# Gated channel cross-attention, shared gated FFN and top-two routed experts

A Trainium2 kernel in raw Bass, and a series of changes to it. Each change is traced through the code, then its result is given.

The kernel walks four batches of four 128-row tiles. For each batch it projects queries and keys, forms a softmax, mixes `x` with it, adds the gated result and normalises. It then runs a shared gated FFN in three chunks and a router, scatters rows to DRAM regions for the routed experts, and adds their weighted products back. Most products are three matmuls over a high and a low half: ScalarE makes most high halves, from PSUM or SBUF, while VectorE and GpSimd make the low halves. Each engine runs its own program, and PSUM is used as eight fixed banks. Named semaphores that count upward, plus DMA semaphores in steps of 16, are the only order between engines and DMA queues.

## The inputs

The reference program's inputs, by name, type and shape:

~~~text
x: float32 [4, 512, 512]
ctx_1024: float32 [4, 512, 256]
g_xattn: float32 [1]
g_ffn: float32 [1]
L0_xattn_Wq: float32 [128, 256]
L0_xattn_bq: float32 [128]
L0_xattn_Wk: float32 [128, 256]
L0_xattn_bk: float32 [128]
L0_ffn_router_w: float32 [8, 512]
L0_ffn_shared_gate: float32 [352, 512]
L0_ffn_shared_up: float32 [352, 512]
L0_ffn_shared_down: float32 [512, 352]
L0_ffn_w_gate: float32 [8, 352, 512]
L0_ffn_w_up: float32 [8, 352, 512]
L0_ffn_w_down: float32 [8, 512, 352]
~~~

## The kernel

This version passes the check below. Parts that the changes do not touch are left out, as marked.

~~~python
from contextlib import ExitStack
import concourse.bass as bass
from concourse import mybir
ALU = mybir.AluOpType
ACT = mybir.ActivationFunctionType
AX = mybir.AxisListType
F32 = mybir.dt.float32
F32R = mybir.dt.float32r
BF16 = mybir.dt.bfloat16
U32 = mybir.dt.uint32
P = 128
EPS = 1e-5
TAKEN = 1e30
TOP = 2
def at_least(eng, sem, n):
    if n > 0:
        eng.wait_ge(sem, n)
def gated_block(nc, x, xT, ctxT, small, wqk, sguT, sdT, wguT, wdT, out):
    NB, L, N = x.shape
    C = ctxT.shape[1]
    D = wqk.shape[3]
    E = wguT.shape[0]
    I = sdT.shape[0]
    LT, NT, CT = L // P, N // P, C // P
    KI = [P, P, I - 2 * P]
    IT = len(KI)
    TT = NB * LT
    TOK = TT * P
    ROW = N // 2 + 2
    DST, WT = N // 2, N // 2 + 1
    GU = 2 * I + E
    REG = P + TOK
    NE = (TOK * TOP + (P - 1) * E) // P
    SLOTS = 4
    NQ = (NE + 2) // SLOTS + 1
    SEG = NB * E
    SETTLED = [(TOK * TOP * (b + 1) // NB + (P - 1) * E) // P for b in range(NB)]
    last_b = NB - 1
    LATE = 1 << 15
    assert E * REG + P <= LATE
    HOT = 6
    ORDER = [IT - 1] + list(range(IT - 1))
    Z_BANK = [2, 3, 4, 5]
    DOWN_BANK = [6, 7, 0, 1]
    LAST_K = IT - 1
    Z_AT = [25, 33]
    ADD_AT = 24
    xg = nc.dram_tensor("xg", (E * REG + P, ROW), U32, kind="Internal").ap()
    z = nc.dram_tensor("z", (TOP * TOK + NE * P, N), BF16, kind="Internal").ap()
    with ExitStack() as ctx:
        def sb(name, shape, dt=F32):
            return ctx.enter_context(nc.sbuf_tensor(name, shape, dt))
        def sem(name):
            return ctx.enter_context(nc.semaphore(name))
        bank = [ctx.enter_context(nc.psum_tensor(f"bank{i}", [P, 512], F32)) for i in range(8)]
# ... lines 56 to 111 left out
        KP = NT // 2
# ... lines 113 to 170 left out
        xtb = xt[:].rearrange("p s r -> p (s r)").bitcast(BF16).rearrange("p (s r) -> p s r", s=SLOTS)
        lnb_rows = [v[:].rearrange("p j r -> p (j r)").bitcast(BF16).rearrange("p (j r) -> p j r", j=LT)[:, :, 0:N] for v in lnb]
        def wgu(k, e, lo, n):
            return wgu_lo[:, k, e, lo:lo + n] if k < KP else wgu_hi[:, k - KP, e, lo:lo + n]
        s = {n: sem(n) for n in (
            "ctx_in ctx0a_in ctx0b_in ctx1_in w_in small_in sgu_in sd_in wgu_in wgu2_in wd_in const gates split_hi split_lo "
            "stat1 rstd1 stat2 var2 rstd2 coef ln2 proj qhi0 qhi qlo0 qlo t2 lnThi lnTlo xThi xTlo probT probTlo eng nmax expd rden prb prb0 tp "
            "xmm x1 base lgcopy lgT lgshift rexp pick order weight rank place placed scat scat_end all_rows late rowsb rowsb2 sgate sup sigd hid hhi hlo dm shared "
            "packed xT_in padrows padout tabs spread cxt xev cgu csig ch ct cev cy yev dchain pchain hot zsum first_in comb outd").split()}
        s_xl = [sem(f"xt_in{i}") for i in range(SLOTS)]
        s_yd = [sem(f"y_out{i}") for i in range(SLOTS)]
        s_z = [sem(f"z_in{b}") for b in range(last_b)]
        s_zl = [sem(f"z_last_in{h}") for h in range(2)]
        X_IN = [sem(f"x_in{b}") for b in range(NB)]
        def sup_at(b, c):
            return {(last_b, 0): IT * last_b, (last_b - 1, 2): IT * last_b + 1}.get((b, c), IT * b + c + 1)
        def gate_bank(b, c):
            if b == last_b:
                return bank[2 if c == 1 else 0]
            return bank[{1: 0, 2: 2}.get(c, 2 if b else 3)]
        def up_bank(b, c):
            if (b, c) == (0, 0):
                return bank[2]
            return bank[1 if c == 1 or (b == last_b - 1 and c == 2) else 3]
        def down_bank(b, j):
            return bank[DOWN_BANK[j] if b == last_b else 6 + j % 2]
        def lnT(b):
            return (probT_hi, probT_lo) if b == last_b else (lnT_hi, lnT_lo)
        def logit_bank(b):
            return bank[{last_b: 4, last_b - 1: 1}.get(b, 7)]
        told_at = bank[5][:, 2 * P:2 * P + 3 * NE].rearrange("p (k u) -> p k u", k=3)
        def rank_bank(b):
            return bank[{last_b: 5, last_b - 1: 0}.get(b, 6)]
        QK_BANK = 0
        def energy_bank(b, j):
            if b == last_b:
                return bank[j % 2]
            return bank[((4, 5, 6, 7), (2, 3, 4, 5), (2, 3, 0, 1))[b][j]]
        def ln2_bank(b, j):
            return bank[(6, 7, 2, 3)[j]] if b == 0 else turn_bank(False, j)
        turn_bank = lambda first, j: bank[2 + j if first else 4 + j % 2]
        hot = wgu_lo[:, 0, 0, 0:512]
        CONSTS = 22 + 2 * SLOTS - 1
        block = ctx.enter_context(nc.Block())
        @block.sync
        def _(sp):
            def load_x(b):
                sp.dma_start(acc[:, LT * b:LT * (b + 1), :], x[b].rearrange("(j p) n -> p j n", p=P)).then_inc(X_IN[b], 16)
            def load_ctx(b):
                dst, done = (cx1, "ctx1_in") if b == 1 else (cx, "ctx_in")
                sp.dma_start(dst[:], ctxT[b].rearrange("(k p) l -> p k l", p=P)).then_inc(s[done], 16)
            def load_xT(b):
                sp.dma_start(xT_raw[:], xT[b].rearrange("(k p) l -> p k l", p=P)).then_inc(s["xT_in"], 16)
            for k, done in enumerate(("ctx0a_in", "ctx0b_in")):
                sp.dma_start(cx[:, k, :], ctxT[0, k * P:(k + 1) * P, :]).then_inc(s[done], 16)
            load_xT(0)
            load_ctx(1)
            load_x(0)
            sp.dma_start(sgu_raw[:], sguT.rearrange("(k p) i -> p k i", p=P)).then_inc(s["sgu_in"], 16)
            for k in range(IT):
                sp.dma_start(sd_raw[0:KI[k], k, :], sdT[k * P:k * P + KI[k], :]).then_inc(s["sd_in"], 16)
            sp.wait_ge(s["proj"], 2)
            load_ctx(2)
            sp.wait_ge(s["padrows"], 1)
            for e in range(E + 1):
                sp.dma_start(xg[e * REG:e * REG + P, :], padr[:]).then_inc(s["padout"], 16)
            for b in range(1, NB):
                if b == 2:
                    sp.wait_ge(s["proj"], 6)
                    load_ctx(3)
                sp.wait_ge(s["xThi"], b)
                sp.wait_ge(s["xTlo"], b)
                load_xT(b)
                load_x(b)
            sp.wait_ge(s["padout"], 16 * (E + 1))
            sp.wait_ge(s["scat"], 16 * TOP * LT * last_b)
            sp.wait_ge(s["rowsb"], NB)
            sp.wait_ge(s["rowsb2"], NB)
            sp.wait_ge(s["t2"], TT)
            sp.wait_ge(s["late"], 1)
            def tile_word(u):
                both = sp.value_load(late_i[0:1, u:u + 1], min_val=LATE, max_val=3 * LATE - 1)
                return both, nc.s_assert_within(both % LATE, 0, E * REG, skip_runtime_bounds_check_because="a row of xg by the table")
            def load_tile(u):
                sp.wait_ge(s["xev"], u - SLOTS + 1)
                _, row = tile_word(u)
                sp.dma_start(xt[:, u % SLOTS, :], xg[bass.ds(row, P), :]).then_inc(s_xl[u % SLOTS], 16)
# ... lines 258 to 263 left out
            def products_out(n):
                for r in range(SLOTS):
                    sp.wait_ge(s_yd[r], 16 * len(range(r, n, SLOTS)))
            def load_z(b):
                products_out(SETTLED[b])
                for c in range(TOP):
                    sp.dma_start(z_of[b][:, c], zt[c, :, LT * b:LT * (b + 1)]).then_inc(s_z[b], 16)
            def store(t):
                sp.wait_ge(s["comb"], t + 1)
                sp.dma_start(out[t * P:(t + 1) * P, :], acc[:, t, :]).then_inc(s["outd"], 16)
# ... lines 274 to 295 left out
        def _(pool):
# ... lines 297 to 306 left out
            def iota(t, pattern, base, mult=0):
                nc.gpsimd.iota(t, pattern, base=base, channel_multiplier=mult,
                               allow_small_or_imprecise_dtypes=True).then_inc(s["const"], 1)
# ... lines 310 to 331 left out
            def link(ins):
                chain[0] += 1
                ins.then_inc(s["pchain"], 1)
                pool.wait_ge(s["pchain"], chain[0])
            def gate(c):
                return tg[:, c:c + 1].to_broadcast([P, LT])
            def factor1(b):
                pool.wait_ge(s["stat1"], LT * (b + 1))
                link(nc.gpsimd.tensor_scalar(ve[0][:], mv[0][:, :, 1], EPS, None, ALU.add))
                link(nc.gpsimd.tensor_tensor(rs[0][:], ve[0][:], half[:], ALU.pow))
                nc.gpsimd.tensor_tensor(rs[0][:], rs[0][:], gate(0), ALU.mult).then_inc(s["rstd1"], 1)
            def factors2(b):
                pool.wait_ge(s["var2"], b + 1)
                nc.gpsimd.tensor_tensor(rs[1][:], ve[1][:], half[:], ALU.pow).then_inc(s["rstd2"], 1)
                pool.wait_ge(s["rstd2"], b + 1)
                if b:
                    pool.wait_ge(s["base"], LT * b)
                link(nc.gpsimd.tensor_tensor(grow[:], rs[1][:], gate(1), ALU.mult))
                link(nc.gpsimd.tensor_tensor(grow[:], grow[:], ones[:, 0:LT], ALU.add))
                link(nc.gpsimd.tensor_tensor(drop[:], rs[1][:], gate(2), ALU.mult))
                nc.gpsimd.tensor_tensor(drop[:], drop[:], mv[1][:, :, 0], ALU.mult).then_inc(s["coef"], 1)
            def x_low(b):
                pool.wait_ge(s["xThi"], b + 1)
                at_least(pool, s["xmm"], LT * b)
                nc.gpsimd.tensor_tensor(xT_lo[:], xT_raw[:], xT_hi[:].bitcast(F32), ALU.subtract).then_inc(s["xTlo"], 1)
            pool.wait_ge(s["xT_in"], 16)
            nc.gpsimd.tensor_copy(xT_hi[:], xT_raw[:]).then_inc(s["xThi"], 1)
            x_low(0)
            pool.wait_ge(s["gates"], 2)
            factor1(0)
            pool.wait_ge(s["split_hi"], 1)
            nc.gpsimd.tensor_tensor(sgu_lo[:], sgu_raw[:], sgu_hi[:].bitcast(F32), ALU.subtract).then_inc(s["split_lo"], 1)
            for k in range(KP):
                pool.dma_start(wgu_lo[:, k], wguT[:, k * P:(k + 1) * P, :].rearrange("e p i -> p e i")).then_inc(s["wgu_in"], 16)
            def down_low():
                for k in range(IT):
                    pool.wait_ge(s["split_hi"], 2 + k)
                    nc.gpsimd.tensor_tensor(sd_lo[0:KI[k], k, :], sd_raw[0:KI[k], k, :], sd_hi[0:KI[k], k, :].bitcast(F32),
                                            ALU.subtract).then_inc(s["split_lo"], 1)
            def hidden_low(b, c):
                n = IT * b + c
                m = KI[ORDER[c]]
                pool.wait_ge(s["hhi"], n + 1)
                nc.gpsimd.tensor_tensor(hT_lo[0:m, ORDER[c], :], sig[0:m, n % 2, :], hT_hi[0:m, ORDER[c], :].bitcast(F32),
                                        ALU.subtract).then_inc(s["hlo"], 1)
            def scatter(b, c):
                pool.wait_ge(s["order"], TOP * (b + 1))
# ... lines 379 to 381 left out
                for j in range(LT):
                    nc.gpsimd.indirect_dma_start(
                        out=xg, out_offset=bass.IndirectOffsetOnAxis(ap=slot[:, c, j:j + 1], axis=0),
                        in_=lnb[c][:, j, :], in_offset=None).then_inc(s["scat" if b < last_b else "scat_end"], 16)
            def rows_copy(b):
                pool.wait_ge(s["ln2"], LT * (b + 1))
                if b:
                    pool.wait_ge(s["scat"], 16 * TOP * LT * b)
                nc.gpsimd.tensor_copy(lnb_rows[0], lnr2[:]).then_inc(s["rowsb"], 1)
            for b in range(last_b - 1):
# ... lines 392 to 395 left out
                if b == 0:
                    down_low()
                    pool.wait_ge(s["padout"], 16 * (E + 1))
                if b == 0:
                    pool.wait_ge(s["placed"], TOP)
                x_low(b + 1)
                if b == 0:
                    factor1(1)
                hidden_low(b, 0)
                hidden_low(b, 1)
                scatter(b, 0)
                hidden_low(b, 2)
                scatter(b, 1)
            b = last_b - 1
            factors2(b)
            factor1(last_b)
            x_low(last_b)
            rows_copy(b)
            pool.wait_ge(s["xTlo"], NB)
            pool.wait_ge(s["eng"], TT)
            pool.wait_ge(s["tp"], TT)
            for k in range(KP, NT):
                pool.dma_start(wgu_hi[:, k - KP], wguT[:, k * P:(k + 1) * P, :].rearrange("e p i -> p e i")).then_inc(s["wgu2_in"], 16)
# ... lines 419 to 429 left out
            def send(u, r):
                pool.wait_ge(s["yev"], u + 1)
                nc.gpsimd.indirect_dma_start(
                    out=z, out_offset=bass.IndirectOffsetOnAxis(ap=dest[:, u:u + 1], axis=0),
                    in_=ysb[:, r, :], in_offset=None).then_inc(s_yd[r], 16)
# ... lines 435 to 437 left out
        def _(pe):
            def turn(src, dst):
                for k in range(NT):
                    mm = pe.transpose(dst[:, k * P:(k + 1) * P], src[:, k * P:(k + 1) * P], ident[:])
                return mm
            def three(dst, a_hi, a_lo, b_hi, b_lo, first, last_):
                pe.matmul(dst, a_lo, b_hi, start=first, stop=False)
                pe.matmul(dst, a_hi, b_lo, start=False, stop=False)
                return pe.matmul(dst, a_hi, b_hi, start=False, stop=last_)
            def project(b, n, ks=range(CT)):
                if ks[0] == 0:
                    if b == 1:
                        pe.wait_ge(s["ctx1_in"], 16)
                        pe.wait_ge(s["qlo"], 2)
                    else:
                        pe.wait_ge(s["ctx_in"], 16 * (b - 1))
                        pe.wait_ge(*((s["qlo"], 4) if b == 2 else (s["expd"], LT * b)))
                for k in ks:
                    mm = pe.matmul(bank[QK_BANK + n][:, :], wqk_sb[:, k, n, :], (cx1 if b == 1 else cx)[:, k, :], start=(k == 0), stop=(k == CT - 1))
                if ks[-1] == CT - 1:
                    mm.then_inc(s["proj"], 1)
            def project_first():
                pe.wait_ge(s["w_in"], 16)
                for k, done in enumerate(("ctx0a_in", "ctx0b_in")):
                    pe.wait_ge(s[done], 16)
                    for n in (1, 0):
                        mm = pe.matmul(bank[QK_BANK + n][:, :], wqk_sb[:, k, n, :], cx[:, k, :], start=(k == 0), stop=(k == CT - 1))
                        if k == CT - 1:
                            mm.then_inc(s["proj"], 1)
            def energy(b, j):
                pe.wait_ge(s["qlo"], 2 * (b + 1))
                if b == 2:
                    pe.wait_ge(s["hid"], IT * (b - 1))
                elif b == last_b and j < 2:
                    pe.wait_ge(s["hid"], IT * (b - 2) + 2)
                elif b == last_b:
                    pe.wait_ge(s["expd"], LT * b + j - 1)
                tok = slice(j * P, (j + 1) * P)
                three(energy_bank(b, j)[:, :], q_hi[:, tok], q_lo[:, tok], k_hi[:], k_lo[:], True, True).then_inc(s["eng"], 1)
            def turn_prob(b, j):
                if b or j == 0:
                    pe.wait_ge(s["prb"], LT * (b - 1) + j + 2 if b else 1)
                else:
                    pe.wait_ge(s["prb0"], j)
                if b and j >= 2:
                    pe.wait_ge(s["probTlo"], LT * b + j - 1)
                elif b:
                    pe.wait_ge(s["lnTlo"], LT * (b - 1) + j + 3)
                turn(prob[:, j], turn_bank(b == 0, j)).then_inc(s["tp"], 1)
            def mix(b, rows=range(LT)):
                pe.wait_ge(s["probT"], LT * (b + 1))
                pe.wait_ge(s["xTlo"], b + 1)
                for j in rows:
                    if j >= 2:
                        pe.wait_ge(s["x1"], LT * b + j - 1)
                    elif b == last_b:
                        pe.wait_ge(s["shared"], LT * (b - 2) + j + 3)
                    elif b:
                        pe.wait_ge(s["place"], b)
                    dst, tok = bank[6 + j % 2][:, :], slice(j * P, (j + 1) * P)
                    if j == 0:
                        for k in range(NT):
                            pe.matmul(dst, xT_lo[:, k, tok], probT_hi[:, k, :], start=(k == 0), stop=False)
                            pe.matmul(dst, xT_hi[:, k, tok], probT_hi[:, k, :], start=False, stop=False)
                        pe.wait_ge(s["probTlo"], LT * (b + 1))
                        for k in range(NT):
                            mm = pe.matmul(dst, xT_hi[:, k, tok], probT_lo[:, k, :], start=False, stop=(k == NT - 1))
                    else:
                        for k in range(NT):
                            mm = three(dst, xT_hi[:, k, tok], xT_lo[:, k, tok],
                                       probT_hi[:, k, :], probT_lo[:, k, :], k == 0, k == NT - 1)
                    mm.then_inc(s["xmm"], 1)
            def turn_ln2(b, j):
                pe.wait_ge(s["ln2"], LT * b + j + 1)
                if b == 0:
                    if j >= 2:
                        pe.wait_ge(s["expd"], LT + j - 1)
                elif j >= 2:
                    pe.wait_ge(s["lnTlo"], LT * b + j - 1)
                else:
                    pe.wait_ge(s["probTlo"], LT * b + j + 3)
                turn(lnr2[:, j], ln2_bank(b, j)).then_inc(s["t2"], 1)
            def turn_logits(b):
                pe.wait_ge(s["lgcopy"], b + 1)
                if b == last_b:
                    pe.wait_ge(s["lnTlo"], TT)
                elif b == last_b - 1:
                    pe.wait_ge(s["expd"], TT)
                elif b:
                    pe.wait_ge(s["shared"], LT * b)
                else:
                    pe.wait_ge(s["x1"], LT)
                for j in range(LT):
                    mm = pe.transpose(logit_bank(b)[:, j * E:(j + 1) * E], lgT[0:E, j * P:(j + 1) * P], ident[0:E, 0:E])
                mm.then_inc(s["lgT"], 1)
            def rank(b):
                pe.wait_ge(s["pick"], b + 1)
                sel = picked[:].rearrange("p j e -> p (j e)")
                pe.matmul(rank_bank(b)[:, 0:LT * E], trib[:], sel, start=True, stop=True)
                pe.matmul(rank_bank(b)[:, LT * E:2 * LT * E], onesb[:], sel, start=True, stop=True).then_inc(s["rank"], 1)
            def wide_shared(b, c, half_, ks=range(NT)):
                row = ORDER[c]
                m = KI[row] + (E if half_ and row == IT - 1 else 0)
                dst = (gate_bank, up_bank)[half_](b, c)
                hi, lo = lnT(b)
                if b == 0 and c == 0:
                    pe.wait_ge(s["split_lo"], 1)
                if ks[0] == 0:
                    wide_free(b, c, half_)
                o_ = half_ * I + row * P
                if (c, half_) == (0, 1):
                    pe.wait_ge(s["lnThi"], LT * (b + 1))
                    if b == 0:
                        pe.wait_ge(s["lnTlo"], LT - 1)
                    for k in ks:
                        pe.matmul(dst[0:m, :], sgu_lo[:, k, o_:o_ + m], hi[:, k, :], start=(k == 0), stop=False)
                        pe.matmul(dst[0:m, :], sgu_hi[:, k, o_:o_ + m], hi[:, k, :], start=False, stop=False)
                    pe.wait_ge(s["lnTlo"], LT * (b + 1))
                    for k in ks:
                        mm = pe.matmul(dst[0:m, :], sgu_hi[:, k, o_:o_ + m], lo[:, k, :], start=False, stop=(k == NT - 1))
                    mm.then_inc(s["sup"], 1)
                    return
                pe.wait_ge(s["lnTlo"], LT * (b + 1))
                for k in ks:
                    mm = three(dst[0:m, :], sgu_hi[:, k, o_:o_ + m], sgu_lo[:, k, o_:o_ + m],
                               hi[:, k, :], lo[:, k, :], k == 0, k == NT - 1)
                if ks[-1] == NT - 1:
                    mm.then_inc(s[("sgate", "sup")[half_]], 1)
            def wide_free(b, c, half_):
                n = IT * b + c
                if b == last_b and c == 2:
                    pe.wait_ge(*((s["sigd"], IT * b + 1) if half_ == 0 else (s["hid"], IT * b + 1)))
                elif b == last_b and c == 1:
                    pe.wait_ge(*((s["sigd"], IT * b) if half_ == 0 else (s["hid"], IT * b)))
                elif b == last_b:
                    pe.wait_ge(s["hid"], IT * (b - 1) + 2 - half_)
                elif b == last_b - 1 and c == 2:
                    pe.wait_ge(s["hid"], n if half_ else n - 1)
                elif b == last_b - 1 and c == 1:
                    pe.wait_ge(s["place"], b + 1)
                elif c == 0:
                    at_least(pe, s["hid"], IT * b)
                elif c == 1:
                    pe.wait_ge(s["qlo"], 2 * (b + 3))
                else:
                    pe.wait_ge(s["hid"], IT * b + 1)
            def down(b, j, parts=range(IT)):
                dst = down_bank(b, j)
                if b == 0 and j == 0:
                    pe.wait_ge(s["split_lo"], 1 + IT)
                if parts[0] == 0:
                    if b == last_b:
                        pe.wait_ge(*((s["yev"], NE) if j < 2 else (s["ch"], NE)))
                    elif j >= 2:
                        pe.wait_ge(s["shared"], LT * b + j - 1)
                    else:
                        pe.wait_ge(s["x1"], LT * (b + 1) + j + 3)
                tok = slice(j * P, (j + 1) * P)
                for c in parts:
                    pe.wait_ge(s["hlo"], IT * b + c + 1)
                    k = ORDER[c]
                    m = KI[k]
                    mm = three(dst[:, :], hT_hi[0:m, k, tok], hT_lo[0:m, k, tok],
                               sd_hi[0:m, k, :], sd_lo[0:m, k, :], c == 0, c == IT - 1 and b < last_b)
                if parts[-1] == IT - 1 and b < last_b:
                    mm.then_inc(s["dm"], 1)
            pe.wait_ge(s["hot"], 1)
            for _ in range(HOT):
                pe.matmul(bank[7][:, :], hot[:, 0:P], hot, start=True, stop=True)
            project_first()
            pe.wait_ge(s["qhi0"], 1)
            for j in range(2):
                tok = slice(j * P, (j + 1) * P)
                pe.matmul(energy_bank(0, j)[:, :], q_hi[:, tok], k_hi[:], start=True, stop=False)
            pe.wait_ge(s["qlo"], 1)
            for j in range(2):
                tok = slice(j * P, (j + 1) * P)
                pe.matmul(energy_bank(0, j)[:, :], q_hi[:, tok], k_lo[:], start=False, stop=False)
            pe.wait_ge(s["qlo0"], 1)
            for j in range(2):
                tok = slice(j * P, (j + 1) * P)
                pe.matmul(energy_bank(0, j)[:, :], q_lo[:, tok], k_hi[:], start=False, stop=True).then_inc(s["eng"], 1)
            energy(0, 2)
            energy(0, 3)
            project(1, 0)
# ... lines 623 to 667 left out
            energy(last_b, 2)
            mix(b, range(2, 3))
            energy(last_b, 3)
            mix(b, range(3, 4))
            down(b - 1, 0)
            down(b - 1, 1)
            turn_ln2(b, 0)
            turn_ln2(b, 1)
            down(b - 1, 2)
            turn_ln2(b, 2)
            turn_ln2(b, 3)
            down(b - 1, 3)
            turn_prob(last_b, 0)
            turn_prob(last_b, 1)
            wide_shared(b, 0, 1)
# ... lines 683 to 708 left out
            def spread():
                pe.wait_ge(s["tabs"], 1)
                pe.matmul(told_at.rearrange("p k u -> p (k u)"), ones[:], diag[:].rearrange("p k u -> p (k u)"),
                          start=True, stop=True).then_inc(s["spread"], 1)
            def experts(q):
                w = pe.value_load(epack_i[0:1, q:q + 1], min_val=0, max_val=E ** (2 * SLOTS - 1) - 1)
                return [(w // E ** i) % E for i in range(2 * SLOTS - 1)]
# ... lines 716 to 785 left out
            def routed_last(j):
                dst = down_bank(last_b, j)
                pe.wait_ge(s_zl[j // 2], 16 * TOP)
                pe.matmul(dst[:, :], identb[:], z_of[last_b][:, 0, j, :], start=False, stop=False)
                pe.matmul(dst[:, :], identb[:], z_of[last_b][:, 1, j, :], start=False, stop=True).then_inc(s["dm"], 1)
# ... lines 791 to 798 left out
        def _(act):
            def leave(dst, src, done):
                act.copy(dst, src[:, :].rearrange("p (k l) -> p k l", k=NT)).then_inc(s[done], 1)
            def qk(b):
                at_least(act, s["eng"], LT * b)
                for n, (dst, bias) in enumerate(((q_hi, bq_sb), (k_hi, bk_sb))):
                    act.wait_ge(s["proj"], 2 * b + n + 1)
                    act.activation(dst[:], bank[QK_BANK + n][:, :], ACT.Identity, bias=bias).then_inc(s["qhi"], 1)
            def x_high(b):
                act.wait_ge(s["xT_in"], 16 * (b + 1))
                at_least(act, s["xmm"], LT * b)
                act.copy(xT_hi[:], xT_raw[:]).then_inc(s["xThi"], 1)
            def soft(b, j):
                act.wait_ge(s["nmax"], LT * b + j + 1)
                at_least(act, s["tp"], LT * b)
                dst = energy_bank(0, j)[:, :] if b == 0 and j else prob[:, j, :]
                act.activation(dst, energy_bank(b, j)[:, :], ACT.Exp, bias=nmx[:, j:j + 1],
                               accum_out=den[:, j:j + 1]).then_inc(s["expd"], 1)
            def normalise(b, j):
                act.wait_ge(s["rden"], LT * b + j + 1)
                act.activation(prob[:, j, :], prob[:, j, :], ACT.Identity, bias=less_mean[:],
                               scale=rden[:, j:j + 1]).then_inc(s["prb"], 1)
            def rows_again(b):
                act.wait_ge(s["ln2"], LT * (b + 1))
                at_least(act, s["scat"], 16 * TOP * LT * b)
                act.copy(lnb_rows[1], lnr2[:]).then_inc(s["rowsb2"], 1)
            def prob_high(b, j):
                at_least(act, s["xmm"], LT * b)
                act.wait_ge(s["tp"], LT * b + j + 1)
                leave(probT_hi[:, :, j * P:(j + 1) * P], turn_bank(b == 0, j), "probT")
            def ln2_high(b, j):
# ... lines 830 to 833 left out
                else:
                    at_least(act, s["sup"], IT * b)
                act.wait_ge(s["t2"], LT * b + j + 1)
                leave(lnT(b)[0][:, :, j * P:(j + 1) * P], ln2_bank(b, j), "lnThi")
            def gate_shared(b, c):
                n = IT * b + c
                m = KI[ORDER[c]]
                act.wait_ge(s["sgate"], n + 1)
                at_least(act, s["hlo"], n - 1)
                act.activation(sig[0:m, n % 2, :], gate_bank(b, c)[0:m, :], ACT.Sigmoid).then_inc(s["sigd"], 1)
            def hidden_high(b, c):
                n = IT * b + c
                m = KI[ORDER[c]]
                act.wait_ge(s["hid"], n + 1)
                at_least(act, s["dm"], LT * b)
                if n == 0:
                    act.wait_ge(s["split_lo"], 1 + IT)
                act.copy(hT_hi[0:m, ORDER[c], :], sig[0:m, n % 2, :]).then_inc(s["hhi"], 1)
            def logits_out(b):
                m = KI[IT - 1]
                act.wait_ge(s["sup"], sup_at(b, 0))
                at_least(act, s["lgT"], b)
                act.copy(lgT[0:E, :], up_bank(b, 0)[m:m + E, :]).then_inc(s["lgcopy"], 1)
            def add_ln2(b, j):
                act.wait_ge(s["coef"], b + 1)
                act.wait_ge(s["ln2"], LT * (b + 1))
                t = LT * b + j
                act.activation(acc[:, t, :], acc[:, t, :], ACT.Identity, bias=drop[:, j:j + 1],
                               scale=grow[:, j:j + 1]).then_inc(s["base"], 1)
            act.dma_start(wqk_sb[:], wqk).then_inc(s["w_in"], 16)
            act.dma_start(small_sb[:], small).then_inc(s["small_in"], 16)
            act.wait_ge(s["small_in"], 16)
            act.activation(tg[:, 0:2], g_sb, ACT.Tanh).then_inc(s["gates"], 1)
            act.activation(tg[:, 2:3], g_sb[:, 1:2], ACT.Tanh, scale=-1.0).then_inc(s["gates"], 1)
            act.wait_ge(s["const"], CONSTS)
            act.activation(warm[:], less_mean[:], ACT.Exp)
            act.wait_ge(s["proj"], 1)
            act.activation(k_hi[:], bank[QK_BANK + 1][:, :], ACT.Identity, bias=bk_sb).then_inc(s["qhi"], 1)
            act.wait_ge(s["proj"], 2)
            act.activation(q_hi[:, 0:2 * P], bank[QK_BANK][:, 0:2 * P], ACT.Identity, bias=bq_sb).then_inc(s["qhi0"], 1)
            act.activation(q_hi[:, 2 * P:L], bank[QK_BANK][:, 2 * P:L], ACT.Identity, bias=bq_sb).then_inc(s["qhi"], 1)
            soft(0, 0)
            soft(0, 1)
            normalise(0, 0)
            soft(0, 2)
            soft(0, 3)
            for j in range(LT):
                prob_high(0, j)
            qk(1)
            act.wait_ge(s["sgu_in"], 16)
            act.copy(sgu_hi[:], sgu_raw[:]).then_inc(s["split_hi"], 1)
            act.wait_ge(s["sd_in"], 16 * IT)
            for k in range(IT):
                act.copy(sd_hi[0:KI[k], k, :], sd_raw[0:KI[k], k, :]).then_inc(s["split_hi"], 1)
            def choice_exp(b):
                act.wait_ge(s["lgshift"], 2 * (b + 1))
                at_least(act, s["weight"], b)
                act.activation(rexp_sb[:], shifted[:], ACT.Exp).then_inc(s["rexp"], 1)
            for b in range(last_b - 1):
# ... lines 893 to 897 left out
                if b == 0:
# ... lines 899 to 902 left out
                    qk(b + 2)
                    logits_out(b)
                    x_high(b + 1)
                    for j in range(LT):
                        normalise(b + 1, j)
                    choice_exp(b)
                    rows_again(b)
                else:
                    soft(b + 1, 2)
                    soft(b + 1, 3)
                    ln2_high(b, 2)
                    ln2_high(b, 3)
                    x_high(b + 1)
                    rows_again(b)
                    qk(b + 2)
                    for j in range(LT):
                        normalise(b + 1, j)
                    logits_out(b)
                    choice_exp(b)
                gate_shared(b, 0)
                gate_shared(b, 1)
                add_ln2(b, 0)
                add_ln2(b, 1)
                hidden_high(b, 0)
                add_ln2(b, 2)
                add_ln2(b, 3)
                prob_high(b + 1, 0)
                prob_high(b + 1, 1)
# ... lines 931 to 973 left out
            def sigmoid(u, v):
                act.wait_ge(s["cgu"], u + 1)
                at_least(act, s["ch"], u - 1)
                act.activation(sigc[:, v, :], bank[2 * v][:, 0:I], ACT.Sigmoid).then_inc(s["csig"], 1)
            def hidden_out(u, v):
                act.wait_ge(s["ct"], u + 1)
                at_least(act, s["cy"], u - 1)
                act.copy(hTb[:, v], bankHT[:, 0:IT * P].rearrange("p (k l) -> p k l", k=IT)).then_inc(s["cev"], 1)
            def result(u, v, slot_, q):
                act.wait_ge(s["cy"], u + 1)
                at_least(act, s_yd[slot_], 16 * q)
                act.activation(ysb[:, slot_, :], bank[6 + v][:, :], ACT.Identity, scale=wt[:, u:u + 1].bitcast(F32)).then_inc(s["yev"], 1)
# ... lines 986 to 999 left out
        def _(dve):
            V = nc.vector
            chain = [0]
            def link(ins):
                chain[0] += 1
                ins.then_inc(s["dchain"], 1)
                dve.wait_ge(s["dchain"], chain[0])
            def statistics(rows, n, b, j):
                link(V.bn_stats(out=st[n][:, j, :], in_=rows))
                V.bn_aggr(out=mv[n][:, j, :], in_=st[n][:, j, :]).then_inc(s[f"stat{n + 1}"], 1)
            def variance(b):
                dve.wait_ge(s["stat2"], LT * (b + 1))
                V.tensor_scalar(ve[1][:], mv[1][:, :, 1], EPS, None, ALU.add).then_inc(s["var2"], 1)
            def ln1_stats(b, j):
                dve.wait_ge(X_IN[b], 16)
                statistics(acc[:, LT * b + j, :], 0, b, j)
            def qk_low(b):
                for n, (dst, hi, bias) in enumerate(((q_lo, q_hi, bq_sb), (k_lo, k_hi, bk_sb))):
                    dve.wait_ge(s["qhi"], 2 * b + n + 1)
                    V.scalar_tensor_tensor(out=dst[:], in0=bank[QK_BANK + n][:, :], scalar=bias, in1=hi[:].bitcast(F32),
                                           op0=ALU.add, op1=ALU.subtract).then_inc(s["qlo"], 1)
            def row_max(b, j):
                dve.wait_ge(s["eng"], LT * b + j + 1)
                V.tensor_reduce(nmx[:, j:j + 1], energy_bank(b, j)[:, :], AX.X, ALU.max, negate=True).then_inc(s["nmax"], 1)
            def over_sum(b, j):
                dve.wait_ge(s["expd"], LT * b + j + 1)
                at_least(dve, s["prb"], b and LT * (b - 1) + 1)
                V.reciprocal(rden[:, j:j + 1], den[:, j:j + 1]).then_inc(s["rden"], 1)
            def centred(j):
                dve.wait_ge(s["rden"], j + 1)
                V.tensor_scalar(prob[:, j, :], energy_bank(0, j)[:, :], rden[:, j:j + 1], -1.0 / N, ALU.mult, ALU.add).then_inc(s["prb0"], 1)
            def residual(b, rows=range(LT)):
                dve.wait_ge(s["rstd1"], b + 1)
                early = 0 < b < last_b
                if early and rows[0] == 0:
                    ln1_stats(b + 1, 0)
                for j in rows:
                    t = LT * b + j
                    dve.wait_ge(s["xmm"], t + 1)
                    V.scalar_tensor_tensor(out=acc[:, t, :], in0=bank[6 + j % 2][:, :], scalar=rs[0][:, j:j + 1],
                                           in1=acc[:, t, :], op0=ALU.mult, op1=ALU.add).then_inc(s["x1"], 1)
                    dve.wait_ge(s["x1"], t + 1)
                    statistics(acc[:, t, :], 1, b, j)
                    if early and j + 1 < LT:
                        ln1_stats(b + 1, j + 1)
            def ln2_apply(b):
                variance(b)
                if b < last_b - 1:
                    row_max(b + 1, 0)
                    row_max(b + 1, 1)
                dve.wait_ge(s["rstd2"], b + 1)
                at_least(dve, s["t2"], LT * b)
                at_least(dve, s["rowsb"], b)
                at_least(dve, s["rowsb2"], b)
                for j in range(LT):
                    t = LT * b + j
                    V.tensor_scalar(lnr2[:, j, :], acc[:, t, :], mv[1][:, j, 0:1], rs[1][:, j:j + 1],
                                    ALU.subtract, ALU.mult).then_inc(s["ln2"], 1)
            def low(dst, hi, src, b, done_hi, done_lo, j):
                tok = slice(j * P, (j + 1) * P)
                dve.wait_ge(s[done_hi], LT * b + j + 1)
                V.tensor_tensor(dst[:, :, tok], src[:, :].rearrange("p (k l) -> p k l", k=NT),
                                hi[:, :, tok].bitcast(F32), ALU.subtract).then_inc(s[done_lo], 1)
            def prob_low(b, j):
                at_least(dve, s["xmm"], LT * b)
                low(probT_lo, probT_hi, turn_bank(b == 0, j), b, "probT", "probTlo", j)
# ... lines 1066 to 1071 left out
            def over_e(v):
                return v.rearrange("p (j a) -> p j a", a=1).to_broadcast([P, v.shape[1], E])
# ... lines 1074 to 1170 left out
            def shared_hidden(b, c):
                n = IT * b + c
                m = KI[ORDER[c]]
                dve.wait_ge(s["sigd"], n + 1)
                dve.wait_ge(s["sup"], sup_at(b, c))
                V.tensor_tensor(sig[0:m, n % 2, :], sig[0:m, n % 2, :], up_bank(b, c)[0:m, :], ALU.mult).then_inc(s["hid"], 1)
            def hidden_low(b, c):
                n = IT * b + c
                k = ORDER[c]
                m = KI[k]
                dve.wait_ge(s["hhi"], n + 1)
                V.tensor_tensor(hT_lo[0:m, k, :], sig[0:m, n % 2, :], hT_hi[0:m, k, :].bitcast(F32),
                                ALU.subtract).then_inc(s["hlo"], 1)
            def shared_out(b, j):
                t = LT * b + j
                dve.wait_ge(s["dm"], t + 1)
                dve.wait_ge(s["base"], t + 1)
                V.scalar_tensor_tensor(out=acc[:, t, :], in0=down_bank(b, j)[:, :], scalar=tg[:, 1:2],
                                       in1=acc[:, t, :], op0=ALU.mult, op1=ALU.add).then_inc(s["shared"], 1)
            V.memset(hot, 0.0).then_inc(s["hot"], 1)
            dve.wait_ge(s["small_in"], 16)
            dve.wait_ge(s["qhi"], 1)
            V.scalar_tensor_tensor(out=k_lo[:], in0=bank[QK_BANK + 1][:, :], scalar=bk_sb, in1=k_hi[:].bitcast(F32),
                                   op0=ALU.add, op1=ALU.subtract).then_inc(s["qlo"], 1)
            dve.wait_ge(s["qhi"], 2)
            V.scalar_tensor_tensor(out=q_lo[:, 0:2 * P], in0=bank[QK_BANK][:, 0:2 * P], scalar=bq_sb,
                                   in1=q_hi[:, 0:2 * P].bitcast(F32), op0=ALU.add, op1=ALU.subtract).then_inc(s["qlo0"], 1)
            V.scalar_tensor_tensor(out=q_lo[:, 2 * P:L], in0=bank[QK_BANK][:, 2 * P:L], scalar=bq_sb,
                                   in1=q_hi[:, 2 * P:L].bitcast(F32), op0=ALU.add, op1=ALU.subtract).then_inc(s["qlo"], 1)
            row_max(0, 0)
            row_max(0, 1)
            row_max(0, 2)
            over_sum(0, 0)
            row_max(0, 3)
            for j in range(1, LT):
# ... lines 1206 to 1210 left out
            dve.wait_ge(s["gates"], 2)
            for j in range(LT):
                ln1_stats(0, j)
            for b in range(last_b - 1):
                if b == 0:
                    qk_low(1)
                residual(b)
                ln2_apply(b)
                row_max(b + 1, 2)
                if b == 0:
                    for j in range(LT):
                        ln2_low(0, j)
                    row_max(1, 3)
# ... lines 1224 to 1305 left out
            def hidden(u, v):
                dve.wait_ge(s["csig"], u + 1)
                at_least(dve, s["ct"], u - 1)
                V.tensor_tensor(hrow[:, v, 0:I], sigc[:, v, :], bank[2 * v + 1][:, 0:I], ALU.mult).then_inc(s["ch"], 1)
# ... lines 1310 to 1355 left out
def kernel(x, ctx_1024, g_xattn, g_ffn, L0_xattn_Wq, L0_xattn_bq, L0_xattn_Wk, L0_xattn_bk, L0_ffn_router_w,
# ... lines 1357 to 1361 left out
    T = lambda a: np.asarray(a).swapaxes(-1, -2)
# ... lines 1363 to 1373 left out
    args = [nc.dram_tensor(n, a.shape, mb.dt.from_np(a.dtype), kind="ExternalInput").ap() for n, a in arrays.items()]
    shape = np.asarray(x).shape
    o = nc.dram_tensor("out", (shape[0] * shape[1], shape[2]), mb.dt.float32, kind="ExternalOutput").ap()
# ... lines 1377 to 1380 left out
~~~

## The check

Each version is built for the chip and then run in the instruction-level simulator with its race detector on. The run must end, and the outputs must be finite and agree with the reference within bounds. A version can fail by a data race (a PSUM bank conflict among them), a semaphore race, a deadlock, NaN or inf, wrong values, a read of memory that it has not written, or a refusal by the build. The simulator fills memory that was never written with NaN and refuses most reads of bytes that still belong to an earlier tile.

## Change 1, to the kernel above

~~~diff
--- before.py
+++ after.py
@@ -187,10 +187,8 @@
         def gate_bank(b, c):
             if b == last_b:
                 return bank[2 if c == 1 else 0]
-            return bank[{1: 0, 2: 2}.get(c, 2 if b else 3)]
+            return bank[0 if c == 1 else 2]
         def up_bank(b, c):
-            if (b, c) == (0, 0):
-                return bank[2]
             return bank[1 if c == 1 or (b == last_b - 1 and c == 2) else 3]
         def down_bank(b, j):
             return bank[DOWN_BANK[j] if b == last_b else 6 + j % 2]
@@ -547,8 +545,6 @@
                 o_ = half_ * I + row * P
                 if (c, half_) == (0, 1):
                     pe.wait_ge(s["lnThi"], LT * (b + 1))
-                    if b == 0:
-                        pe.wait_ge(s["lnTlo"], LT - 1)
                     for k in ks:
                         pe.matmul(dst[0:m, :], sgu_lo[:, k, o_:o_ + m], hi[:, k, :], start=(k == 0), stop=False)
                         pe.matmul(dst[0:m, :], sgu_hi[:, k, o_:o_ + m], hi[:, k, :], start=False, stop=False)
@@ -1192,9 +1188,10 @@
             dve.wait_ge(s["qhi"], 1)
             V.scalar_tensor_tensor(out=k_lo[:], in0=bank[QK_BANK + 1][:, :], scalar=bk_sb, in1=k_hi[:].bitcast(F32),
                                    op0=ALU.add, op1=ALU.subtract).then_inc(s["qlo"], 1)
-            dve.wait_ge(s["qhi"], 2)
+            dve.wait_ge(s["qhi0"], 1)
             V.scalar_tensor_tensor(out=q_lo[:, 0:2 * P], in0=bank[QK_BANK][:, 0:2 * P], scalar=bq_sb,
                                    in1=q_hi[:, 0:2 * P].bitcast(F32), op0=ALU.add, op1=ALU.subtract).then_inc(s["qlo0"], 1)
+            dve.wait_ge(s["qhi"], 2)
             V.scalar_tensor_tensor(out=q_lo[:, 2 * P:L], in0=bank[QK_BANK][:, 2 * P:L], scalar=bq_sb,
                                    in1=q_hi[:, 2 * P:L].bitcast(F32), op0=ALU.add, op1=ALU.subtract).then_inc(s["qlo"], 1)
             row_max(0, 0)
~~~

The change swaps the PSUM banks of the gate and up products for batch 0, chunk 0, drops a partial `lnTlo` wait before the up product, and lets VectorE start the first half of `q_lo` on `qhi0`. Two things are to be checked: whether `ln2_low` has finished reading `bank[3]` before the up product writes it, and whether `qhi0` covers everything the first `q_lo` instruction reads.

`ln2_bank(0, 3)` is `bank[3]`, and `up_bank(0, 0)` now returns `bank[3]` as well. `ln2_low(0, 3)` reads that bank, and its end is the fourth `lnTlo` increment. The up product issues eight matmuls behind `split_lo` at 1 and `lnThi` at 4, a ScalarE count, and waits for `lnTlo` at 4 only after them. That is a fault, but `ln2_low` stands behind `residual(0)` on VectorE's queue, so the `q_lo` instructions come first.

ScalarE makes `q_hi` with two activations, and both read `bank[QK_BANK]`, bank 0. The one on columns 0 to 255 posts `qhi0`; the one on columns 256 to 511 follows with no wait between and brings `qhi` to 2. `qhi0` at 1 covers the data of the first `q_lo` instruction, but not the bank: VectorE reads bank 0 on all partitions while the second activation reads it too. `qhi` at 2 is awaited only before the next instruction.

The Trainium skill's page "PSUM — Partial Sum Buffer" forbids two engines in one bank and quadrant at once, reads and disjoint columns included; on the chip such readers mostly get wrong data.

Verdict: it fails with a data race.

Result: the version failed with a data race.

~~~text
PsumBankConflict: PSUM bank conflict (core 0): DVE READ(bank0) and the earlier Activation READ(bank0) both use PSUM bank 0, partitions 0-31, and nothing orders them: the earlier instruction is Activation instruction #8 and engine DVE is only synchronized with Activation instructions through #7. Two engines may not access one 2048-byte PSUM bank within the same 32-partition quadrant at the same time, reads included and whether or not their bytes overlap (here partitions 0-127 on Activation and 0-127 on DVE): the bank is one single-ported RAM per partition and the hardware does not arbitrate. On trn2 the NEFF runs to completion and NRT reports TRAINIUM_NC_ERROR_TYPE_PSUM_COLLISION (NRT_EXEC_COMPLETED_WITH_ERR, code 1004), a colliding read can return corrupted data and a colliding Activation or DVE write is mostly dropped; measured for every pairing of a PE write, an Activation read or write and a DVE read or write in one block, clean across quadrants and across banks. Order the two with a semaphore wait, or put them on different banks. (neuron-cc's scheduler fences such pairs, in a pass concourse does not run; Tile serializes the accesses to each PSUM bank.)
[cut]
~~~

## Change 2, to the kernel above

~~~diff
--- before.py
+++ after.py
@@ -187,10 +187,8 @@
         def gate_bank(b, c):
             if b == last_b:
                 return bank[2 if c == 1 else 0]
-            return bank[{1: 0, 2: 2}.get(c, 2 if b else 3)]
+            return bank[0 if c == 1 else 2]
         def up_bank(b, c):
-            if (b, c) == (0, 0):
-                return bank[2]
             return bank[1 if c == 1 or (b == last_b - 1 and c == 2) else 3]
         def down_bank(b, j):
             return bank[DOWN_BANK[j] if b == last_b else 6 + j % 2]
@@ -547,8 +545,6 @@
                 o_ = half_ * I + row * P
                 if (c, half_) == (0, 1):
                     pe.wait_ge(s["lnThi"], LT * (b + 1))
-                    if b == 0:
-                        pe.wait_ge(s["lnTlo"], LT - 1)
                     for k in ks:
                         pe.matmul(dst[0:m, :], sgu_lo[:, k, o_:o_ + m], hi[:, k, :], start=(k == 0), stop=False)
                         pe.matmul(dst[0:m, :], sgu_hi[:, k, o_:o_ + m], hi[:, k, :], start=False, stop=False)
~~~

The change moves batch 0's first gate product to `bank[2]` and its first up product to `bank[3]`, and removes the batch 0 wait on `lnTlo` at `LT - 1`. Two things are to be checked: whether `logits_out(0)` has read `bank[3]` before `wide_shared(0, 2, 1)` overwrites it, and whether every `ln2_low` read of `bank[3]` precedes the first up product there.

`logits_out(0)` reads rows `m:m + E` of `up_bank(0, 0)`, now `bank[3]`, and `up_bank(0, 2)` is `bank[3]` too. For batch 0, chunk 2, `wide_free` ends in `pe.wait_ge(s["hid"], IT * b + 1)`, so `hid` at 1. `shared_hidden(0, 0)` posts that after `sigd` at 1, and `gate_shared(0, 0)` posts `sigd` behind `logits_out(0)` on ScalarE's strict FIFO queue. The logits are read before chunk 2 overwrites them, so this place holds.

`ln2_bank(0, j)` runs through banks 6, 7, 2, 3, so `ln2_low(0, 3)` reads `bank[3]`, and the fourth `lnTlo` increment marks the end of that read. The first up product's own waits are `split_lo` at 1, nothing from `at_least(pe, s["hid"], IT * b)` with 0, and `lnThi` at 4. `low` also starts on the high count, which is 4 for row 3.

One ScalarE increment therefore releases both engines. TensorE issues eight matmuls into `bank[3]`, beginning with `start=(k == 0)`, while VectorE still reads it; the wait for `lnTlo` at 4 stands after them. A TensorE write meets a VectorE read in one bank, unordered.

Verdict: it fails with a data race.

Result: the version failed with a data race.

~~~text
PsumBankConflict: PSUM bank conflict (core 0): PE WRITE(bank3) and the earlier DVE READ(bank3) both use PSUM bank 3, partitions 0-31, and nothing orders them: the earlier instruction is DVE instruction #53 and engine PE is only synchronized with DVE instructions through #48. Two engines may not access one 2048-byte PSUM bank within the same 32-partition quadrant at the same time, reads included and whether or not their bytes overlap (here partitions 0-127 on DVE and 0-103 on PE): the bank is one single-ported RAM per partition and the hardware does not arbitrate. On trn2 the NEFF runs to completion and NRT reports TRAINIUM_NC_ERROR_TYPE_PSUM_COLLISION (NRT_EXEC_COMPLETED_WITH_ERR, code 1004), a colliding read can return corrupted data and a colliding Activation or DVE write is mostly dropped; measured for every pairing of a PE write, an Activation read or write and a DVE read or write in one block, clean across quadrants and across banks. Order the two with a semaphore wait, or put them on different banks. (neuron-cc's scheduler fences such pairs, in a pass concourse does not run; Tile serializes the accesses to each PSUM bank.)
[cut]
~~~

## Change 3, to the kernel above

~~~diff
--- before.py
+++ after.py
@@ -485,7 +485,7 @@
                     pe.wait_ge(s["lnTlo"], LT * (b - 1) + j + 3)
                 turn(prob[:, j], turn_bank(b == 0, j)).then_inc(s["tp"], 1)
             def mix(b, rows=range(LT)):
-                pe.wait_ge(s["probT"], LT * (b + 1))
+                pe.wait_ge(s["probTlo"], LT * (b + 1))
                 pe.wait_ge(s["xTlo"], b + 1)
                 for j in rows:
                     if j >= 2:
@@ -494,18 +494,9 @@
                         pe.wait_ge(s["shared"], LT * (b - 2) + j + 3)
                     elif b:
                         pe.wait_ge(s["place"], b)
-                    dst, tok = bank[6 + j % 2][:, :], slice(j * P, (j + 1) * P)
-                    if j == 0:
-                        for k in range(NT):
-                            pe.matmul(dst, xT_lo[:, k, tok], probT_hi[:, k, :], start=(k == 0), stop=False)
-                            pe.matmul(dst, xT_hi[:, k, tok], probT_hi[:, k, :], start=False, stop=False)
-                        pe.wait_ge(s["probTlo"], LT * (b + 1))
-                        for k in range(NT):
-                            mm = pe.matmul(dst, xT_hi[:, k, tok], probT_lo[:, k, :], start=False, stop=(k == NT - 1))
-                    else:
-                        for k in range(NT):
-                            mm = three(dst, xT_hi[:, k, tok], xT_lo[:, k, tok],
-                                       probT_hi[:, k, :], probT_lo[:, k, :], k == 0, k == NT - 1)
+                    for k in range(NT):
+                        mm = three(bank[6 + j % 2][:, :], xT_hi[:, k, j * P:(j + 1) * P], xT_lo[:, k, j * P:(j + 1) * P],
+                                   probT_hi[:, k, :], probT_lo[:, k, :], k == 0, k == NT - 1)
                     mm.then_inc(s["xmm"], 1)
             def turn_ln2(b, j):
                 pe.wait_ge(s["ln2"], LT * b + j + 1)
~~~

The change makes `mix` wait for `probTlo` instead of `probT` at its start and computes row 0 with the same `three` loop as the other rows. Two things are to be checked: whether `probTlo` at `LT * (b + 1)` also implies that `probT_hi` is complete, and whether the earlier wait can always be met without work that `mix` itself must first release.

`prob_low(b, j)` calls `low` with `probT` and `probTlo`: VectorE waits for `probT` at `LT * b + j + 1`, then posts `probTlo` once. `prob_low(b + 1, j)` waits for `xmm` at `LT * (b + 1)`, which `mix(b)` supplies. When `mix(b)` starts, `probTlo` at `LT * (b + 1)` is therefore four rows from each of batches 0 to b. Row 3 of batch b had seen `probT` at `LT * (b + 1)`, so all four blocks of `probT_hi` are written.

The removed code already waited for `probTlo` at `LT * (b + 1)` before row 0's `mm.then_inc(s["xmm"], 1)`, and its eight earlier matmuls carried no increment, so they released nobody. `prob_low(b, j)` and `prob_high(b, j)` ask of `xmm` only `LT * b`, which earlier batches supply. Rows 2 and 3 wait for `x1`, and `residual` posts that after row 0's `xmm`, so row 0 has passed the same wait before them.

Row 0 still sums twelve products in `bank[6]`, with `start` on the first and `stop` on the last; only their order differs.

Verdict: it passes the check.

Result: the version passed the check.

## Change 4, to the kernel above

~~~diff
--- before.py
+++ after.py
@@ -221,6 +221,7 @@
                 sp.dma_start(dst[:], ctxT[b].rearrange("(k p) l -> p k l", p=P)).then_inc(s[done], 16)
             def load_xT(b):
                 sp.dma_start(xT_raw[:], xT[b].rearrange("(k p) l -> p k l", p=P)).then_inc(s["xT_in"], 16)
+            sp.dma_start(wqk_sb[:], wqk).then_inc(s["w_in"], 16)
             for k, done in enumerate(("ctx0a_in", "ctx0b_in")):
                 sp.dma_start(cx[:, k, :], ctxT[0, k * P:(k + 1) * P, :]).then_inc(s[done], 16)
             load_xT(0)
@@ -475,10 +476,7 @@
                 tok = slice(j * P, (j + 1) * P)
                 three(energy_bank(b, j)[:, :], q_hi[:, tok], q_lo[:, tok], k_hi[:], k_lo[:], True, True).then_inc(s["eng"], 1)
             def turn_prob(b, j):
-                if b or j == 0:
-                    pe.wait_ge(s["prb"], LT * (b - 1) + j + 2 if b else 1)
-                else:
-                    pe.wait_ge(s["prb0"], j)
+                pe.wait_ge(s["prb"], LT * b + j + 1)
                 if b and j >= 2:
                     pe.wait_ge(s["probTlo"], LT * b + j - 1)
                 elif b:
~~~

The change adds a load of `wqk_sb` on the sync queue and makes `turn_prob` wait on `prb` at `LT * b + j + 1` in every batch. Two things are to be checked: whether `w_in` at 16 still means that `wqk_sb` has fully landed and is no longer being written, and whether the increments of `prb` reach each count that `turn_prob` awaits.

The diff adds `sp.dma_start(wqk_sb[:], wqk).then_inc(s["w_in"], 16)` at the head of the sync program, and ScalarE's `act.dma_start(wqk_sb[:], wqk)` with the same increment stays. Both write all 128 partitions of `wqk_sb`, from two queues, and neither waits for the other, so two writes of one buffer are unordered. `w_in` now climbs to 32, while `project_first` waits for 16.

The bytes written are equal, yet the count is not safe on a chip. The Trainium skill's page "DMA: Bandwidth & Descriptors" says each DMA posts one increment per engine it uses and that two DMAs in flight on one semaphore can fill each other's count. The same eight engines finishing both loads make 16 while the other half of `wqk_sb` can still be unwritten.

The second place is broken too. In batch 0 only `normalise(0, 0)` posts `prb`; `centred` posts `prb0`. `turn_prob(0, 1)` waits for `prb` at 2, the next `normalise` stands behind `prob_high(0, 1)` on ScalarE, and that waits for `tp` at 2 from `turn_prob(0, 1)`. This circle lies after the projections, whereas the two loads open their queues, so the unordered writes are met first.

Verdict: it fails with a data race.

Result: the version failed with a data race.

~~~text
RaceCondition: Single-core race (core 0)
WRITE(wqk_sb_64) without proper synchronization with prior op WRITE(wqk_sb_64) that updates w_in to 16, but this WRITE only waited on w_in >= 0. Both are SDMA packets (numbered per (queue, engine) ring, over the whole run, in the order their producers registered them): prior is packets on HWDGE queue of SP (qSPDynamicHW) engines 0,1,2,3,4,5,6,7,8,9,10,11,12,13,14,15 (#0 on engine 0); current is packets on HWDGE queue of Activation (qActDynamicHW) engines 0,1,2,3,4,5,6,7,8,9,10,11,12,13,14,15 (#0 on engine 0): different DMA queues, and nothing but a waited semaphore orders packets across queues [cut]
[cut]
~~~
